# A change to a kernel

A Trainium2 kernel in Tile. Each change is traced through the code before it is run; then its result is given, and at the end why.

## The inputs

The reference program's inputs, by name, type and shape:

~~~text
x: float32 [64, 32, 512]
itok_B_0_15: int32 [64]
itok_B_6_15: int32 [64]
itok_Bx16_0_63: int32 [64, 16]
itok_B_207_1644: int32 [64]
L0_cond_weights: float32 [16, 32, 32]
L1_cond_base_weight: float32 [512, 512]
L1_cond_base_bias: float32 [512]
L1_cond_lora_A_w: float32 [32, 16, 512]
L1_cond_lora_B_w: float32 [32, 512, 16]
L2_cond_Wq: float32 [4096, 512]
L2_cond_Wk: float32 [1024, 512]
L2_cond_Wv: float32 [1024, 512]
L2_cond_Wo: float32 [512, 4096]
L2_cond_q_norm_w: float32 [128]
L2_cond_k_norm_w: float32 [128]
L2_cond_k_cache: float32 [64, 32, 8, 128]
L2_cond_v_cache: float32 [64, 32, 8, 128]
L3_cond_weights: float32 [16, 32, 32]
~~~

## The kernel

This version passes the check below. Parts that the changes do not touch are left out, as marked.

~~~python
import math
from contextlib import ExitStack
import numpy as np
import concourse.bass as bass
import concourse.tile as tile
from concourse import mybir
from concourse._compat import with_exitstack
from concourse.masks import make_identity
F32 = mybir.dt.float32
I32 = mybir.dt.int32
AF = mybir.ActivationFunctionType
ALU = mybir.AluOpType
AX = mybir.AxisListType
PSUM = bass.MemoryType.PSUM
# ... lines 15 to 23 left out
P = 128
B, S, HID = 64, 32, 512
NT = B * S // P
NB = P // S
NC = HID // P
D = 128
HK, REP = 8, 4
NPAIR = HK // 2
NG = 2
KG = HK // NG
L = 512
LA = L + S
PAGES, PSIZE = 64, 32
NPP = L // PSIZE
# ... lines 38 to 71 left out
):
    nc = tc.nc
    def across(ap, n):
        return bass.AP(tensor=ap.tensor, offset=ap.offset, ap=[[0, P], [1, n]])
# ... lines 76 to 84 left out
    wpool = ctx.enter_context(tc.tile_pool(name="weights", bufs=1))
# ... lines 86 to 90 left out
    same = const.tile([P, P], F32, name="same")
# ... lines 92 to 116 left out
    table = ints_sb[:, I_TABLE : I_TABLE + B * NC]
# ... lines 118 to 132 left out
    w_sb = {}
    def load_kv_weights(g, kind, i, queue=nc.sync):
        if i == 0:
            w_sb[kind] = wpool.tile(
                [P, NC, KG * D], F32, name=f"w{'kv'[kind]}{g}", tag=f"w{kind}"
            )
        queue.dma_start(
            out=w_sb[kind][:, :, i * 2 * D : (i + 1) * 2 * D],
            in_=wkv[2 * g + i][:, :, kind * 2 * D : (kind + 1) * 2 * D],
        )
    def load_q_weights(g, k, i, queue=nc.sync):
        if i == 0:
            w_sb["q", k] = wpool.tile([P, NC, REP * D], F32, name=f"wq{g}_{k}", tag=f"w{2 + k}")
        part = slice(i * NC // 2, (i + 1) * NC // 2)
        queue.dma_start(out=w_sb["q", k][:, part], in_=wq[KG * g + k][:, part])
    def load_o_weights(k, i, queue=nc.sync):
        if i == 0:
            tag = f"w{(1, 0, 2, 3, 4, 5, 6, 7)[k]}"
            w_sb["o", k] = wpool.tile([P, REP, HID], F32, name=f"wo{k}", tag=tag)
        part = slice(i * REP // 2, (i + 1) * REP // 2)
        queue.dma_start(out=w_sb["o", k][:, part], in_=wo[k][:, part])
    x_dram = [dram.tile([P, HID], F32, name=f"x_{t}") for t in range(NT)]
    xT_dram = [dram.tile([P, NC, P], F32, name=f"xT_{t}") for t in range(NT)]
    xS_dram = [dram.tile([P, 2, NC, P], F32, name=f"xS_{p}") for p in range(NT // 2)]
    rot_dram = [dram.tile([P, 4, D], F32, name=f"rot_{t}") for t in range(NT)]
    kT_dram = [dram.tile([PAGES, D, KG * PSIZE], F32, name=f"kT_{g}") for g in range(NG)]
    v_dram = [dram.tile([PAGES * PSIZE, KG * D], F32, name=f"v_{g}") for g in range(NG)]
    vn_dram = [
        [dram.tile([P, KG * D], F32, name=f"vn_{g}_{t}") for t in range(NT)] for g in range(NG)
    ]
    o_dram = [
        [dram.tile([P, KG * REP, P], F32, name=f"o_{g}_{t}") for t in range(NT)] for g in range(NG)
    ]
    with ExitStack() as l2:
        proj = ExitStack()
        proj_pool = proj.enter_context(tc.tile_pool(name="proj", bufs=1, side="right"))
        first = ExitStack()
        first_pool = first.enter_context(tc.tile_pool(name="first", bufs=1, side="right"))
        start = ExitStack()
        start_pool = start.enter_context(tc.tile_pool(name="start", bufs=1, side="right"))
        front_pool = l2.enter_context(tc.tile_pool(name="front", bufs=1))
        ps_s = l2.enter_context(tc.tile_pool(name="ps_s", bufs=1, space=PSUM))
        ps_t = l2.enter_context(tc.tile_pool(name="ps_t", bufs=1, space=PSUM))
        ps_m = l2.enter_context(tc.tile_pool(name="ps_m", bufs=1, space=PSUM))
        ps_a = first.enter_context(tc.tile_pool(name="ps_a", bufs=1, space=PSUM))
        room = {}
# ... lines 179 to 181 left out
        steps = [(g, t) for g in range(NG) for t in range(NT)]
        units = [(s, j) for s in range(len(steps)) for j in range(NB)]
        lo, hi = slice(0, NC // 2), slice(NC // 2, NC)
        class Turn:
            def __init__(self, g, c, pool, bufs):
                self.g, self.c, self.pool, self.bufs = g, c, pool, bufs
                self.first = 2 * g * PAGES * PSIZE + c * P
                self.rows = pool.tile([P, 2, 2 * D], F32, name="page_rows", bufs=bufs[0])
                nc.sync.dma_start(out=self.rows, in_=self.cached(0))
            def cached(self, what):
                return bass.AP(
                    tensor=kv_cache.tensor,
                    offset=kv_cache.offset + self.first * 4 * D + what * 2 * D,
                    ap=[[4 * D, P], [PAGES * PSIZE * 4 * D, 2], [1, 2 * D]],
                )
            def turn(self):
                if self.g:
                    self.ps = room["o"].tile([P, HID], F32, name="pageT_ps", tag="o3")
                else:
                    self.ps = ps_s.tile([P, 2 * HID], F32, name="s_ps")
                for k in range(KG):
                    nc.tensor.transpose(
                        self.ps[:, k * P : (k + 1) * P],
# ... lines 205 to 207 left out
            def keep(self):
                self.turned = self.pool.tile(
                    [P, 4, KG, PSIZE], F32, name="page_T", bufs=self.bufs[1]
                )
                nc.scalar.copy(
                    self.turned, self.ps[:, :HID].rearrange("d (k p s) -> d p k s", k=KG, p=4)
                )
            def store(self):
# ... lines 216 to 225 left out
        def angles():
            raw_of = {}
            for name, src in (("q", q_norm), ("k", k_norm)):
                raw_of[name] = start_pool.tile([P, 2, D // 2], F32, name=f"{name}_raw")
                nc.sync.dma_start(
                    out=raw_of[name].rearrange("p a b -> p (a b)"), in_=across(src, D)
                )
            freq = start_pool.tile([P, D // 2], F32, name="freq")
            nc.sync.dma_start(out=freq, in_=across(inv_freq, D // 2))
# ... lines 235 to 240 left out
            trig = w_sb["trig"] = wpool.tile([P, 2, NT, D // 2], F32, name="trig", tag="w8")
            first_two = wpool.tile([P, 2, NT, D // 2], F32, name="angles", tag="w6")
            last_two = wpool.tile([P, 2, n], F32, name="rests", tag="w7")
# ... lines 244 to 264 left out
            nc.vector.tensor_scalar(turns, turns, ROUND, None, ALU.subtract)
# ... lines 266 to 279 left out
            for name, scale in (("q", -SCALE * ROOT), ("k", ROOT)):
                raw = raw_of[name]
                for what in ("cos", "sin"):
                    norm_w[name, what] = start_pool.tile(
                        [P, 2, D // 2], F32, name=f"{name}_{what}"
# ... lines 285 to 289 left out
        def rotary(t):
            rot = start_pool.tile([P, 4, D], F32, name="rot", bufs=2)
            for i, (name, what) in enumerate(
                (("q", "cos"), ("q", "sin"), ("k", "cos"), ("k", "sin"))
            ):
                nc.vector.tensor_tensor(
                    rot[:, i, :].rearrange("p (a b) -> p a b", a=2),
                    w_sb["trig"][:, ("cos", "sin").index(what), t, :]
                    .unsqueeze(1)
                    .to_broadcast([P, 2, D // 2]),
                    norm_w[name, what],
# ... lines 301 to 303 left out
        def store_rotary(t):
            nc.sync.dma_start(out=rot_dram[t], in_=rot_of.pop(t))
        class First:
            def __init__(self, t):
                self.t = t
                self.x = first_pool.tile([P, HID], F32, name="x_sb", bufs=5)
                nc.sync.dma_start(out=self.x, in_=x[t * P : (t + 1) * P, :])
            def fetch(self):
                self.rows = first_pool.tile([P, S], F32, name="mix_rows", bufs=2)
                gather(self.rows, w0, cond_rows[:, self.t : self.t + 1])
                if self.t % 2 == 0:
                    at = slice(self.t // 2, self.t // 2 + 1)
                    lora["a"] = first_pool.tile([P, HID], F32, name="a_rows")
                    gather(lora["a"], lora_a, lora["rows"][:, at])
                    lora["b"] = first_pool.tile([P, HID], F32, name="b_rows", bufs=2)
                    gather(lora["b"], lora_b, lora["rows"][:, at])
                self.b_rows = lora["b"]
            def diagonal(self):
                self.diag = first_pool.tile([P, NB, S], F32, name="mix_diag", bufs=2)
# ... lines 323 to 328 left out
            def mix(self):
                self.ps = ps_a.tile([P, HID], F32, name="mix_ps", tag="mix")
                nc.tensor.matmul(
                    self.ps,
# ... lines 333 to 337 left out
            def add(self):
                nc.vector.tensor_tensor(self.x, self.ps, self.x, ALU.add)
            def bias(self):
                nc.gpsimd.tensor_tensor(self.x, self.x, lora["bias"], ALU.add)
            def turn(self, src, name, tag):
                self.ps_of_turn = ps_a.tile([P, NC, P], F32, name=f"{name}_ps", tag=tag)
                for c in range(NC):
# ... lines 345 to 347 left out
            def turn_a(self):
                self.turn(lora["a"], "aT", "to")
            def keep_a(self):
                lora["aT"] = first_pool.tile([P, NC, P], F32, name="aT")
                nc.scalar.copy(lora["aT"], self.ps_of_turn)
            def turn_x(self):
                self.turn(self.x, "x1T", "tx")
            def keep_x(self):
                self.xT = first_pool.tile([P, NC, P], F32, name="x1T", bufs=2)
                nc.scalar.copy(self.xT, self.ps_of_turn)
            def ranks(self):
                self.h = ps_a.tile([P, P], F32, name="h_ps", tag="tx")
                for c in range(NC):
                    nc.tensor.matmul(
                        self.h,
                        lhsT=lora["aT"][:, c, :],
                        rhs=self.xT[:, c, :],
                        start=(c == 0),
                        stop=(c == NC - 1),
                    )
            def own_ranks(self):
                self.hT = first_pool.tile([P, P], F32, name="hT", bufs=2)
                nc.vector.tensor_tensor(self.hT, self.h, lora["mask"][self.t % 2], ALU.mult)
            def linear(self, chunks):
                if chunks[0] == 0:
                    self.ps = ps_a.tile([P, HID], F32, name="l1_ps", tag="l")
                for c in chunks:
                    nc.tensor.matmul(
                        self.ps,
                        lhsT=self.xT[:, c, :] if c < NC else self.hT,
                        rhs=lora["base"][:, c, :] if c < NC else self.b_rows,
                        start=(c == 0),
                        stop=(c == NC),
# ... lines 381 to 383 left out
            def keep_out(self):
                p, i = divmod(self.t, 2)
                pool = first_pool if p else proj_pool
                name = "ab"[i]
                self.x2T = pool.tile([P, NC, P], F32, name=f"x_{name}")
                nc.scalar.copy(self.x2T, self.ps_of_turn)
                if p == 0:
                    pair_of[0].x[name] = self.x2T
            def sums(self):
                p = self.t // 2
                pool = first_pool if p else proj_pool
                a, b = first_of[self.t - 1].x2T, self.x2T
                s = pool.tile([P, NC, P], F32, name="x_12")
                nc.vector.tensor_tensor(s[:, lo], b[:, lo], b[:, hi], ALU.add)
                nc.vector.tensor_tensor(s[:, hi], s[:, lo], a[:, lo], ALU.subtract)
                r = pool.tile([P, NC, P], F32, name="x_34")
                nc.vector.tensor_tensor(r[:, lo], a[:, lo], b[:, lo], ALU.subtract)
                nc.vector.tensor_tensor(r[:, hi], a[:, hi], s[:, hi], ALU.subtract)
# ... lines 402 to 406 left out
            def store(self):
# ... lines 408 to 411 left out
        lora = {}
        last_scores = []
        def own_ranks(i):
            mask_i = first_pool.tile([P, P], I32, name=f"mask_i{i}")
            nc.gpsimd.iota(
                mask_i, pattern=[[-RANK, NB], [0, S]], base=-i * P // 2, channel_multiplier=1
            )
            low = small.tile([P, P], F32, name="mask_low", bufs=1)
            mask = first_pool.tile([P, P], F32, name=f"lora_mask{i}")
# ... lines 421 to 424 left out
        class Step:
            def __init__(self, s):
                self.g, self.t = steps[s]
                self.qT = {}
        class Pair:
            def __init__(self, i):
# ... lines 431 to 435 left out
                self.steps = []
                for j in (0, 1):
                    s = step_of[2 * i + j] = Step(2 * i + j)
                    self.steps.append(s)
            def load(self, name):
# ... lines 441 to 446 left out
                self.x[name] = proj_pool.tile([P, NC, P], F32, name=f"x_{name}")
                nc.sync.dma_start(out=self.x[name], in_=src)
            def load_rotary(self):
                for i, step in enumerate(self.steps):
                    step.rot = proj_pool.tile([P, 4, D], F32, name=f"rot_{i}")
                    nc.sync.dma_start(out=step.rot, in_=rot_dram[step.t])
        class Plain:
            def __init__(self, pair, i, kind):
                self.pair, self.i, self.kind = pair_of[pair], i, kind
                self.step = self.pair.steps[i]
            def project(self, c):
                if c == 0:
                    self.ps = ps_m.tile([P, HID], F32, name="proj_ps", tag="m")
                nc.tensor.matmul(
                    self.ps,
                    lhsT=self.pair.x["ab"[self.i]][:, c, :],
                    rhs=w_sb[self.kind][:, c, :],
                    start=(c == 0),
                    stop=(c == NC - 1),
                )
            def take_values(self):
                self.v = proj_pool.tile([P, KG * D], F32, name="v_rows")
                nc.scalar.copy(self.v, self.ps)
            def store_values(self):
                nc.sync.dma_start(out=vn_dram[self.step.g][self.step.t], in_=self.v)
            def take_keys(self, norm):
                norm.raw = proj_pool.tile([P, REP, D], F32, name="raw", bufs=6)
                nc.scalar.copy(norm.raw, self.ps.rearrange("p (h d) -> p h d", h=REP))
        def block_sum(b, what):
            if (what, b) == (3, 0):
                for i, tag in ((2, 7), (1, 6), (4, 8)):
                    w_sb["sum", i] = None
            if what != 3 and w_sb["sum", what] is None:
                w_sb["sum", what] = wpool.tile(
                    [P, 2, NC // 2, REP * D], F32, name=f"sum{what}", tag=f"w{ {1: 6, 2: 7, 4: 8}[what]}"
                )
            w = blocks(b)
            a, op, b = {
                3: ("22", ALU.subtract, "3"),
                2: ("3", ALU.add, "11"),
                1: ("22", ALU.subtract, "2"),
                4: ("21", ALU.subtract, "2"),
            }[what]
            nc.vector.tensor_tensor(w[str(what)], w[a], w[b], op)
        def blocks(b):
            even, odd = w_sb["q", 2 * b], w_sb["q", 2 * b + 1]
            found = {"11": even[:, lo], "21": even[:, hi], "3": odd[:, lo], "22": odd[:, hi]}
            for i in (1, 2, 4):
                if w_sb["sum", i] is not None:
                    found[str(i)] = w_sb["sum", i][:, b]
            return found
        class Block:
            ORDER = (
                ("a", lo, "11"),
                ("a", hi, "21"),
                ("12", hi, "2"),
                ("12", lo, "1"),
                ("34", hi, "22"),
                ("34", lo, "3"),
                ("b", hi, "4"),
            )
            def __init__(self, pair, b):
                self.pair, self.b = pair_of[pair], b
            def project(self, i, c):
                x, half, w = self.ORDER[i]
                if c == 0:
                    self.ps = ps_m.tile([P, HID], F32, name="proj_ps", tag="m")
                nc.tensor.matmul(
                    self.ps,
                    lhsT=self.pair.x[x][:, half][:, c, :],
# ... lines 517 to 522 left out
            def add(self, dst, src):
                nc.vector.tensor_tensor(
                    dst, self.ps.rearrange("p (h d) -> p h d", h=REP), src, ALU.add
                )
            def take(self, i, norm):
                if i == 0:
                    self.u = self.new()
                    nc.scalar.copy(self.u, self.ps.rearrange("p (h d) -> p h d", h=REP))
                elif i == 1:
                    norm.raw = self.new()
                    self.add(norm.raw, self.u)
                elif i == 2:
                    self.add(self.u, self.u)
                elif i == 3:
                    self.v = self.new()
                    self.add(self.v, self.u)
                elif i == 4:
                    norm.raw = self.new()
                    self.add(norm.raw, self.v)
                elif i == 5:
# ... lines 543 to 548 left out
        class Norm:
            def __init__(self, pair, i, k=None):
                self.i, self.step, self.k = i, pair_of[pair].steps[i], k
# ... lines 552 to 558 left out
            def power(self):
# ... lines 560 to 568 left out
            def straight(self):
                which = 2 if self.k is None else 0
# ... lines 571 to 577 left out
            def swapped(self):
                which = 3 if self.k is None else 1
                self.b = proj_pool.tile([P, REP, D], F32, name="rot_b", tag="sq", bufs=2)
                half = D // 2
                for i in (0, 1):
                    nc.vector.tensor_tensor(
                        self.b[:, :, i * half : (i + 1) * half],
                        self.raw[:, :, (1 - i) * half : (2 - i) * half],
                        self.step.rot[:, which, i * half : (i + 1) * half]
                        .unsqueeze(1)
                        .to_broadcast([P, REP, half]),
# ... lines 589 to 592 left out
            def turn(self):
                if "o" in room:
                    self.tp = room["o"].tile([P, REP, P], F32, name="head_ps", tag="o3")
# ... lines 596 to 599 left out
            def keep(self):
                if self.k is None:
                    dst = front_pool.tile([P, NB, KG, S], F32, name="kT_new", bufs=3)
                    self.step.kT_new = dst
                else:
                    dst = front_pool.tile(
                        [P, NB, REP, S], F32, name=f"qT_{self.i}", bufs=(4, 6)[self.i]
                    )
                    self.step.qT[self.k] = dst
                nc.scalar.copy(
                    dst.rearrange("p j h s -> p h j s"),
                    self.tp.rearrange("p h (j s) -> p h j s", j=NB),
                )
        class Unit:
            def __init__(self, u):
                self.u = u
                self.s, self.j = units[u]
# ... lines 617 to 624 stand in the diff
                        ints_sb[i * S : i * S + 1, at : at + NC],
                        engines=[SP],
                        min_val=0,
                        max_val=PAGES - 1,
                        skip_runtime_bounds_check_because="a page table holds pages of the cache",
                    )
                    for c in range(NC):
                        nc.sync.dma_start(
                            out=self.kT[:, c * (NPP // NC) + i].rearrange("p k s -> p (k s)"),
                            in_=kT_dram[g][bass.ds(page[c], 1)].rearrange("a d f -> (a d) f"),
                        )
                self.b, self.v = b, []
            def fetch_values(self):
                at = slice(self.b * NC + len(self.v), self.b * NC + len(self.v) + 1)
                v = room["v"].tile([P, KG * D], F32, name="v_sb", bufs=8)
                gather(v, v_dram[self.g][:, :], v_rows[:, at])
                self.v.append(v)
            def mask(self):
                self.pen = room["attn"].tile([P, LA], F32, name="pen")
# ... lines 644 to 646 left out
            def fetch_new(self):
                self.v_new = room["v"].tile([P, D], F32, name="v_new", bufs=3)
# ... lines 649 to 654 left out
            def begin(self):
                nc.scalar.copy(
                    self.kT[:, NPP].rearrange("p k s -> p (k s)"),
                    step_of[self.s].kT_new[:, self.j].rearrange("p k s -> p (k s)"),
                )
                self.new = room["attn"].tile([P, KG, S], F32, name="p_new")
                self.sm, self.total, self.pT, self.o_ps = {}, {}, {}, {}
            def scores(self, k):
                q = step_of[self.s].qT[k][:, self.j].rearrange("p h s -> p (h s)")
                ps = ps_s.tile([P, 2 * HID], F32, name="s_ps")
                last_scores[:] = [ps]
                first, n1 = HID - CUT, CUT // PSIZE
                nc.tensor.matmul(
                    ps[:, first:HID], lhsT=q, rhs=self.kT[:, :n1, k, :], start=True, stop=True
                )
                nc.tensor.matmul(
                    ps[:, HID : first + LA], lhsT=q, rhs=self.kT[:, n1:, k, :], start=True, stop=True
                )
                sm = self.sm[k] = room["attn"].tile([P, LA], F32, name="sm", bufs=3)
                top = small.tile([P, 1], F32, name="top")
                nc.vector.tensor_tensor_reduce(
                    out=sm,
                    in0=ps[:, first : first + LA],
# ... lines 678 to 685 left out
                nc.scalar.activation(sm, sm, AF.Exp, bias=top, scale=-1.0, accum_out=total)
# ... lines 687 to 692 left out
            def flip_new(self):
                if last_scores:
                    ps = last_scores.pop()[:, :P]
                else:
                    ps = ps_s.tile([P, 2 * HID], F32, name="s_ps")[:, :P]
                nc.tensor.transpose(ps, self.new.rearrange("p k s -> p (k s)"), ident)
                self.pT_new = room["attn"].tile([P, P], F32, name="pT_new")
                nc.scalar.copy(self.pT_new, ps)
            def flip(self, k):
                ps = ps_t.tile([P, NC, P], F32, name="pT_ps", tag="t")
                for c in range(NC):
                    nc.tensor.transpose(ps[:, c, :], self.sm[k][:, c * P : (c + 1) * P], ident)
                pT = self.pT[k] = room["attn"].tile([P, NC, P], F32, name="pT")
                nc.vector.tensor_copy(pT, ps)
            def values(self, k):
                if k == 0:
                    self.o_three = room["o"].tile([P, KG - 1, HID], F32, name="o_ps", tag="o")
                    self.o_ps = {i: self.o_three[:, i, :P] for i in range(KG - 1)}
                elif k == KG - 1:
                    self.o_ps[k] = room["o"].tile([P, HID], F32, name="o_ps3", tag="o3")[:, :P]
                for c in range(NC):
# ... lines 714 to 720 left out
            def values_new(self):
                for k in range(KG):
                    rows_k = slice(k * S, (k + 1) * S)
                    nc.tensor.matmul(
                        self.o_ps[k],
                        lhsT=self.v_new[rows_k, :],
                        rhs=self.pT_new[rows_k, :],
                        start=False,
                        stop=True,
                    )
            def finish(self):
                if self.j == 0:
                    oT_of[self.s] = room["attn"].tile([P, KG * REP, P], F32, name="oT", bufs=1)
                dst = oT_of[self.s].rearrange("p (k h) s -> p k h s", k=KG)[
                    :, :, :, self.j * S : (self.j + 1) * S
                ]
                nc.scalar.copy(
                    dst[:, KG - 1], self.o_ps[KG - 1].rearrange("p (h s) -> p h s", h=REP)
                )
                nc.scalar.copy(
                    dst[:, : KG - 1],
# ... lines 742 to 748 stand in the diff
        def run(slot, where):
            for do, args in plan.pop((slot, where), ()):
                do(*args)
        step_of, pair_of, unit_of, turn_of, first_of = {}, {}, {}, {}, {}
        oT_of, rot_of = {}, {}
        pieces = []
        busy = {}
        turning = set()
        def norm_piece(slot):
            if not pieces or pieces[0][0] > slot or busy.get(slot, 0) >= 2:
                return
            busy[slot] = busy.get(slot, 0) + 1
            _, piece, norm = pieces.pop(0)
            piece()
            if norm:
                slot += 1
                while slot in turning or (slot - VLAG) % KG == KG - 1:
# ... lines 766 to 769 left out
        def begin_norm(slot, norm):
            at(slot, "act", norm.squares)
            at(slot + 1, "power", norm.power)
            for piece in (norm.scale, norm.straight, norm.swapped, norm.sum):
                pieces.append((slot + 2, piece, norm if piece == norm.sum else None))
        def begin_plain(pair, i, kind, slots):
            part = Plain(pair, i, kind)
            for c, slot in enumerate(slots):
                at(slot, "pe", part.project, c)
            last = slots[-1]
            if kind:
                at(last, "act", part.take_values)
                at(last, "store", part.store_values)
            else:
                norm = Norm(pair, i)
                at(last, "act", part.take_keys, norm)
                at(last, "pe", begin_norm, last, norm)
        def begin_block(pair, b, slots):
            block = Block(pair, b)
            for i in range(7):
                for c in (0, 1):
                    at(slots[2 * i + c], "pe", block.project, i, c)
                last = slots[2 * i + 1]
                norm = None
                if i in (1, 4, 5, 6):
                    norm = Norm(pair, i // 5, 2 * b + (i in (4, 5)))
                    at(last, "pe", begin_norm, last, norm)
                at(last, "act" if i == 0 else "dve", block.take, i, norm)
                busy[last] = busy.get(last, 0) + (0, 1, 1, 1, 1, 2, 1)[i]
        def call(table, key, name, *args):
            getattr(table[key], name)(*args)
        def make(table, key, what, *args, **kw):
            table[key] = what(*args, **kw)
        WINDOW = 2 * SLOTS
        AHEAD = 1
        n_pairs = len(steps) // 2
        for i in range(n_pairs):
            home = WINDOW * (i - 1) - AHEAD
            g, p = divmod(i, NT // 2)
            if i == 0:
                at(home - 10, "fetch", make, pair_of, 0, Pair, 0)
            for w, name in ((23, "a"), (27, "12"), (30, "34"), (31, "b")):
                if i + 1 < n_pairs:
                    if name == "a":
                        at(home + w, "store", make, pair_of, i + 1, Pair, i + 1)
                    at(home + w, "store", call, pair_of, i + 1, "load", name)
            at(home + 6, "fetch", call, pair_of, i, "load_rotary")
            w = home
            for kind, j, slots in (
                (1, 0, (0, 0, 1, 2)),
                (1, 1, (3, 3, 4, 5)),
                (0, 0, (6, 6, 7, 8)),
                (0, 1, (9, 9, 10, 10)),
            ):
                slots = [home + w for w in slots]
                at(slots[0], "fetch", begin_plain, i, j, kind, slots)
            for b, slots in enumerate(
                (
                    (11, 11, 12, 13, 14, 14, 15, 16, 17, 17, 18, 19, 20, 20),
                    (21, 22, 23, 23, 24, 25, 26, 26, 27, 28, 29, 29, 30, 31),
                )
            ):
                slots = [home + w for w in slots]
                at(slots[0], "fetch", begin_block, i, b, slots)
            if p == 0:
                sums = [(b, what) for b in (0, 1) for what in (3, 2, 1, 4)]
                for w, one in zip((5, 6, 7, 9, 10, 11, 12, 13), sums):
                    at(home + w, "dve", block_sum, *one)
            if p == NT // 2 - 1:
                if g == NG - 1:
                    loads = [(load_o_weights, k) for k in range(2 * KG)]
# ... lines 841 to 849 stand in the diff
        n = KG * len(units)
        begin = -WINDOW - AHEAD - 10
        ready = -6
# ... lines 853 to 863 stand in the diff
            at(home, "turn", call, *f, "turn_x")
# ... lines 865 to 874 stand in the diff
            at(home + 5, "store", call, *f, "store")
            if t % 2:
                at(home + 5, "dve", call, *f, "sums")
                at(home + 6, "store", call, *f, "store_sums")
            home = SLOTS * t + 9
            turning.add(home)
            at(home - 6, "fetch", lambda t: make(turn_of, t, Turn, 1, t, room["pages"], (1, 1)), t)
            at(home, "turn", call, turn_of, t, "turn")
            at(home, "keep", call, turn_of, t, "keep")
            at(home + 1, "store", call, turn_of, t, "store")
# ... lines 885 to 900 stand in the diff
            at(KG * u - 1, "fetch", call, unit_of, u, "fetch_new")
# ... lines 902 to 949 stand in the diff
            new, k = None, i % KG
            if 0 <= i < n:
                new = unit_of[i // KG]
                new.scores(k)
            if LAG <= i < n + LAG:
                turned = unit_of[(i - LAG) // KG]
                turned.flip((i - LAG) % KG)
            run(i, "pe")
            run(i, "power")
            norm_piece(i)
            if LAG <= i < n + LAG and (i - LAG) % KG == KG - 1:
                turned.flip_new()
            run(i, "turn")
            if i >= VLAG:
                old = unit_of[(i - VLAG) // KG]
                old.values((i - VLAG) % KG)
                if (i - VLAG) % KG == KG - 1:
                    old.values_new()
                    at(i, "act", old.finish)
                    if old.j == NB - 1:
                        at(i + 1, "store", old.store)
            if new:
                new.divide(k)
            run(i, "dve")
            norm_piece(i)
            norm_piece(i)
            run(i, "keep")
            run(i, "act")
            run(i, "store")
        with tc.manual_schedule(engines=ENGINES):
            adapt_sb = first_pool.tile([P, NT // 2], I32, name="adapt_sb")
            for i in (0, 1):
                nc.sync.dma_start(
                    out=adapt_sb[i * P // 2 : (i + 1) * P // 2, :],
                    in_=bass.AP(
                        tensor=ints.tensor,
                        offset=ints.offset + I_ADAPT + i,
                        ap=[[2 * N_INT, P // 2], [2, NT // 2]],
# ... lines 988 to 1012 stand in the diff
                    nc.gpsimd.iota(key_i, pattern=[[1, LA]], base=0, channel_multiplier=0)
                    nc.vector.tensor_copy(key_f, key_i)
                    nc.vector.memset(key_f[:, L:], -BIG)
                    v_rows = rows_of(const, "v_rows", table, B * NC, PSIZE, lane32_f)
            assert next(more, "end") == "end"
            for i in range(begin + 11, n + VLAG):
                if i == ready - 1:
                    start.close()
                    room["kT"] = l2.enter_context(tc.tile_pool(name="kT", bufs=2))
                if i == -2:
                    first.close()
                    pages = ExitStack()
                    room["pages"] = pages.enter_context(
                        tc.tile_pool(name="pages", bufs=1, side="right")
                    )
                    room["v"] = l2.enter_context(tc.tile_pool(name="v", bufs=2))
                    room["attn"] = l2.enter_context(tc.tile_pool(name="attn", bufs=2))
                    room["o"] = l2.enter_context(tc.tile_pool(name="ps_o", bufs=1, space=PSUM))
                if i == SLOTS * NT + 8:
                    pages.close()
                if i == n - 27:
                    assert not pieces
                    proj.close()
                    o_pools.append(
                        ctx.enter_context(tc.tile_pool(name="o_first", bufs=1, side="right"))
                    )
                slot(i)
            run(n + VLAG, "store")
        assert not plan and not pieces, plan
    with ExitStack() as l3:
        sums = l3.enter_context(tc.tile_pool(name="sums", bufs=1))
        pool = l3.enter_context(tc.tile_pool(name="out", bufs=1))
        psum = l3.enter_context(tc.tile_pool(name="out_ps", bufs=2, space=PSUM))
        HALF = HID // 2
        def block(g, half):
            cols = slice(half * HALF, (half + 1) * HALF)
            return [w_sb["o", KG * g + k][:, :, cols] for k in range(KG)]
        def new_block(name):
            w = sums.tile([P, KG, REP, HALF], F32, name=name)
            return [w[:, k] for k in range(KG)]
        def combine(dst, a, b, op):
            for d, p, q in zip(dst, a, b):
                nc.vector.tensor_tensor(d, p, q, op)
        def product(o, w):
            ps = psum.tile([P, HID], F32, name="out_ps", tag="p", bufs=6)
            for i in range(KG * REP):
                nc.tensor.matmul(
                    ps[:, :HALF],
                    lhsT=o[:, i, :],
                    rhs=w[i // REP][:, i % REP, :],
                    start=(i == 0),
                    stop=(i == KG * REP - 1),
                )
            return ps[:, :HALF]
        def add(dst, a, b):
            nc.vector.tensor_tensor(dst, a, b, ALU.add)
        w11, w_3, w21, w22 = block(0, 0), block(0, 1), block(1, 0), block(1, 1)
        lo, hi = slice(0, HALF), slice(HALF, HID)
        def mixed(t, x3, diag):
            ps = psum.tile([P, HID], F32, name="mix_ps")
            nc.tensor.matmul(
                ps, lhsT=diag.rearrange("p j c -> p (j c)"), rhs=x3, start=True, stop=True
            )
            y = pool.tile([P, HID], F32, name="y", bufs=2)
            add(y, ps, x3)
            nc.sync.dma_start(out=out[t * P : (t + 1) * P, :], in_=y)
        with tc.manual_schedule(engines=ENGINES):
            waiting = []
            for pair in range(NT // 2):
                t = 2 * pair
                names = ("a11", "a12", "a21", "a22")
                if pair:
                    a11, a12, a21, a22 = [
                        (pool if pair % 2 and name < "a2" else o_pools[0]).tile(
                            [P, KG * REP, P], F32, name="o_in", tag=name
                        )
                        for name in names
                    ]
                    for i, o in enumerate((a11, a12, a21, a22)):
# ... lines 1092 to 1124 stand in the diff
                add(x3[1][:, hi], x3[1][:, hi], p17)
                p_3 = product(a12, w22)
                add(x3[0][:, hi], p_3, x3[0][:, hi])
                p_6 = product(a11, w_2)
                for part in (x3[1][:, lo], x3[1][:, hi], x3[0][:, hi]):
                    add(part, p_6, part)
                p_5 = product(a21, w_1)
                add(x3[1][:, hi], p_5, x3[1][:, hi])
                add(x3[0][:, hi], p_5, x3[0][:, hi])
                diag = [channel_diagonal(pool, w3, t + i) for i in (0, 1)]
                p_4 = product(a22, w_4)
                add(x3[1][:, lo], p_4, x3[1][:, lo])
                waiting = [(t + i, x3[i], diag[i]) for i in (0, 1)]
            for at_last in waiting:
                mixed(*at_last)
def kernel(
    x,
# ... lines 1142 to 1159 left out
):
# ... lines 1161 to 1164 left out
    pages = np.asarray(itok_Bx16_0_63).reshape(B * NC, P // PSIZE)
    ints = np.concatenate(
        [
# ... lines 1168 to 1171 left out
            np.repeat(pages.T, PSIZE, axis=0),
# ... lines 1173 to 1175 left out
    def contraction_first(w, n, width):
        return np.asarray(w).reshape(n, width, NC, P).transpose(0, 3, 2, 1)
    def by_pair(cache):
        return np.asarray(cache).reshape(PAGES * PSIZE, NPAIR, 2 * D).transpose(1, 0, 2)
    arrays = {
# ... lines 1181 to 1184 left out
        "base_w": contraction_first(L1_cond_base_weight, 1, HID)[0],
        "base_b": np.asarray(L1_cond_base_bias),
# ... lines 1187 to 1199 left out
        / np.power(np.float32(THETA), np.arange(0, D, 2, dtype=np.float32) / np.float32(D)),
# ... lines 1201 to 1207 left out
    args.append(nc.dram_tensor("out", (B * S, HID), F32, kind="ExternalOutput").ap())
# ... lines 1209 to 1212 left out
~~~

## The check

Each version is built for the chip and then run in the instruction-level simulator with its race detector on. The run must end, and the outputs must be finite and agree with the reference within bounds. A version can fail by a data race, a semaphore race, a deadlock, NaN or inf, wrong values, a read of memory that it has not written, or a refusal by the build. The simulator fills memory that was never written with NaN and refuses most reads of bytes that still belong to an earlier tile. Tile gives a tile its slot at its first write; tiles of one tag take their slots in the order in which the code first writes them, while other ready work may be reordered; a deadlock over slots is found when the kernel is built.

## Change 1, to the kernel above

~~~diff
--- before.py
+++ after.py
@@ -617,8 +617,7 @@
                 g, t = steps[self.s]
                 self.g, self.t = g, t
                 b = t * NB + self.j
-                pool, tag = (wpool, "w8") if self.u in spare else (room["kT"], "kT")
-                self.kT = pool.tile([P, NPP + 1, KG, PSIZE], F32, name="kT", tag=tag)
+                self.kT = room["kT"].tile([P, NPP + 1, KG, PSIZE], F32, name="kT")
                 at = I_TABLE + b * NC
                 for i in range(NPP // NC):
                     _, page = nc.values_load_multi_w_load_instructions(
@@ -742,7 +741,8 @@
                     self.o_three[:, :, :P].rearrange("p k (h s) -> p k h s", h=REP),
                 )
             def store(self):
-                nc.sync.dma_start(out=o_dram[self.g][self.t], in_=oT_of.pop(self.s))
+                queue = nc.sync if self.s < len(steps) - 3 else nc.gpsimd
+                queue.dma_start(out=o_dram[self.g][self.t], in_=oT_of.pop(self.s))
         plan = {}
         def at(slot, where, do, *args):
             plan.setdefault((slot, where), []).append((do, args))
@@ -841,9 +841,7 @@
                 else:
                     loads = [(load_kv_weights, g + 1, k) for k in (1, 0)]
                     loads += [(load_q_weights, g + 1, k) for k in range(KG)]
-                places = [6, 11, 21, 23, 32, 34, 36, 38]
-                if g == NG - 1:
-                    places[-1] += 4
+                places = [6, 11, 21, 23, 32, 34] + ([27, 25] if g == NG - 1 else [36, 38])
                 for w, load in zip(places, loads):
                     for j in (0, 1):
                         at(home + w + j, "store", *load, j, nc.gpsimd)
@@ -853,11 +851,11 @@
         for t in range(NT):
             home = -WINDOW - AHEAD - 6 + 2 * t
             f = [first_of, t]
-            at(home - 5 if t > 4 else begin + t // 2, "fetch", make, *f, First, t)
+            at(home - 5 if t > 1 else begin, "fetch", make, *f, First, t)
             at(max(begin, home - 4), "pool", call, *f, "fetch")
             at(home - 2, "dve", call, *f, "diagonal")
             at(home - 1, "pe", call, *f, "mix")
-            at(home - 1, "dve", call, *f, "add")
+            at(home - 1, "power", call, *f, "add")
             if t % 2 == 0:
                 at(home - 1, "turn", call, *f, "turn_a")
                 at(home - 1, "keep", call, *f, "keep_a")
@@ -865,10 +863,10 @@
             at(home, "keep", call, *f, "keep_x")
             at(home + 1, "pool", call, *f, "bias")
             at(home + 1, "pe", call, *f, "ranks")
-            at(home + 1, "dve", call, *f, "own_ranks")
+            at(home + 1, "power", call, *f, "own_ranks")
             at(home + 2, "pe", call, *f, "linear", (0, 1, 2))
             at(home + 3, "pe", call, *f, "linear", (3, 4))
-            at(home + 3, "dve", call, *f, "add")
+            at(home + 3, "power", call, *f, "add")
             at(home + 4, "store", call, *f, "store_x")
             at(home + 4, "turn", call, *f, "turn_out")
             at(home + 4, "keep", call, *f, "keep_out")
@@ -885,16 +883,14 @@
         for c in range(NT):
             home = -27 + c
             key = -1 - c
-            at(home - 3 if c > 3 else begin + 2, "fetch", make, turn_of, key, Turn, 0, c, start_pool, (4, 2))
+            at(home - 3 if c > 3 else begin + 8, "fetch", make, turn_of, key, Turn, 0, c, start_pool, (4, 2))
             at(home, "turn", call, turn_of, key, "turn")
             at(home, "keep", call, turn_of, key, "keep")
             at(home + 1, "store", call, turn_of, key, "store")
-            at(begin + 11 + c // 2, "dve", rotary, c)
-            at(begin + 11 + c // 2, "store", store_rotary, c)
-        spare = range(len(units) - 6, len(units), 3)
+            at(begin + 11 + c, "dve", rotary, c)
+            at(begin + 11 + c, "store", store_rotary, c)
         for u in range(len(units)):
-            early_by = u >= spare[0]
-            at(KG * (u - 1 - early_by) if u else ready, "fetch", make, unit_of, u, Unit, u)
+            at(KG * (u - 1) if u else ready, "fetch", make, unit_of, u, Unit, u)
             at(KG * (u - 1) + 1 if u else -1, "pool", call, unit_of, u, "mask")
             for c in range(NC):
                 at(KG * u - 1 + c, "pool", call, unit_of, u, "fetch_values")
@@ -902,48 +898,66 @@
             at(KG * u - 2, "act", call, unit_of, u, "begin")
         early = {}
         o_pools = []
-        def fetch_o(name, g, t, i):
+        def early_tile(name):
+            pool, tag = (wpool, "w8") if name == "a11" else (o_pools[0], "a11" if name == "s3" else name)
+            early[name] = pool.tile([P, KG * REP, P], F32, name="o_in", tag=tag)
+        def fetch_o(name, i):
             if i == 0:
-                pool, tag = (o_pools[0], name) if name else (wpool, "w7")
-                early[name] = pool.tile([P, KG * REP, P], F32, name="o_in", tag=tag)
+                early_tile(name)
             part = slice(i * KG * REP // 2, (i + 1) * KG * REP // 2)
+            g, t = int(name[2]) - 1, int(name[1]) - 1
             nc.gpsimd.dma_start(out=early[name][:, part], in_=o_dram[g][t][:, part])
+        def early_sum(dst, a, b, op, i):
+            if dst not in early:
+                early_tile(dst)
+            part = slice(i * KG * REP // 2, (i + 1) * KG * REP // 2)
+            dst, a, b = [early[name][:, part] for name in (dst, a, b)]
+            nc.vector.tensor_tensor(dst, a, b, op)
         def third_weights(k):
             dst = w_sb["o", k][:, :, HID // 2 :]
             nc.vector.tensor_tensor(dst, w_sb["o", KG + k][:, :, HID // 2 :], dst, ALU.subtract)
-        def early_product(key, name, i):
+        def early_product(name, operand, group, half, i):
             if i == 0:
-                early[key] = ps_m.tile([P, HID], F32, name="proj_ps", tag="m")
-            group = KG * (key[0] == "p2")
+                early[name] = ps_m.tile([P, HID], F32, name="proj_ps", tag="m")
+            columns = slice(half * HID // 2, (half + 1) * HID // 2)
             nc.tensor.matmul(
-                early[key][:, : HID // 2],
-                lhsT=early[name][:, i, :],
-                rhs=w_sb["o", group + i // REP][:, i % REP, : HID // 2],
+                early[name][:, : HID // 2],
+                lhsT=early[operand][:, i, :],
+                rhs=w_sb["o", group * KG + i // REP][:, i % REP, columns],
                 start=(i == 0),
                 stop=(i == KG * REP - 1),
             )
-        def early_keep(key):
-            ps = early[key]
-            early[key] = o_pools[0].tile([P, HID // 2], F32, name=f"{key[0]}_{key[1]}")
-            nc.scalar.copy(early[key], ps[:, : HID // 2])
+        def early_keep(name):
+            ps = early[name]
+            early[name] = o_pools[0].tile([P, HID // 2], F32, name=name)
+            nc.scalar.copy(early[name], ps[:, : HID // 2])
         home = n - 33
-        for key, name, g, fetches, begins, over in (
-            (("p1", 1), None, 0, -5, 0, 8),
-            (("p1", 2), "a21", 0, 6, 9, 8),
-            (("p1", 0), "a11", 0, 9, 17, 8),
-            (("p2", 0), "a12", 1, 13, 25, 11),
+        for name, slots in (
+            ("a11", (-1, 0)),
+            ("a21", (6, 7)),
+            ("a12", (8, 9)),
+            ("a22", (11, 12)),
         ):
-            for i in (0, 1):
-                at(home + fetches + i, "store", fetch_o, name, g, 2 * key[1], i)
+            for i, w in enumerate(slots):
+                at(home + w, "store", fetch_o, name, i)
+        for what, begins, over in (
+            (("p1", "a11", 0, 0), 2, 10),
+            (("p2", "a12", 1, 0), 12, 12),
+            (("p7", "s3", 0, 1), 24, 12),
+        ):
             for i in range(KG * REP):
-                at(home + begins + i * over // (KG * REP), "pe", early_product, key, name, i)
-            at(home + begins + over - 1, "act", early_keep, key)
-        for i in (0, 1):
-            at(home + 18 + i, "store", fetch_o, "a22", 1, 1, i)
-            at(home + 20 + i, "store", fetch_o, "a21", 0, 1, i)
-        home = n - 24
+                at(home + begins + i * over // (KG * REP), "pe", early_product, *what, i)
+            at(home + begins + over - 1, "act", early_keep, what[0])
         for k in range(KG):
-            at(home + 19 + k, "dve", third_weights, k)
+            at(home + 12 + k, "dve", third_weights, k)
+        for what, slots in (
+            (("s3", "a11", "a21", ALU.subtract), (17, 19)),
+            (("a21", "a21", "a22", ALU.add), (21, 22)),
+            (("a11", "a21", "a11", ALU.subtract), (24, 26)),
+            (("a12", "a12", "a11", ALU.subtract), (28, 30)),
+        ):
+            for i, w in enumerate(slots):
+                at(home + w, "dve", early_sum, *what, i)
         def slot(i):
             run(i, "fetch")
             run(i, "pool")
@@ -988,25 +1002,24 @@
                     ),
                 )
             lora["rows"] = rows_of(first_pool, "lora_rows", adapt_sb, NT // 2, RANK, lane16_f)
+            lora["base"] = first_pool.tile([P, NC, HID], F32, name="base_sb")
+            lora["bias"] = first_pool.tile([P, HID], F32, name="bias_sb")
             slot(begin)
             more = angles()
             next(more)
-            lora["base"] = first_pool.tile([P, NC, HID], F32, name="base_sb")
-            nc.sync.dma_start(out=lora["base"], in_=base_w)
-            lora["bias"] = first_pool.tile([P, HID], F32, name="bias_sb")
-            nc.sync.dma_start(out=lora["bias"], in_=across(base_b, HID))
+            nc.gpsimd.dma_start(out=lora["base"], in_=base_w)
+            nc.gpsimd.dma_start(out=lora["bias"], in_=across(base_b, HID))
+            for j in (0, 1):
+                at(begin + 6, "store", load_kv_weights, 0, 1, j)
+                at(begin + 8, "store", load_kv_weights, 0, 0, j)
+            for c in range(2 * KG):
+                at(begin + 9 + c, "store", load_q_weights, 0, c // 2, c % 2)
             for i in range(begin + 1, begin + 11):
                 slot(i)
                 if i == begin + 2:
                     lora["mask"] = [own_ranks(0), own_ranks(1)]
                 for _ in range(2 if i > begin + 2 else 0):
                     next(more, None)
-                c = i - begin - 1
-                if c < 2:
-                    for j in (0, 1):
-                        load_kv_weights(0, 1 - c, j)
-                elif c < 10:
-                    load_q_weights(0, (c - 2) // 2, c % 2)
                 if i == begin + 5:
                     nc.vector.tensor_copy(seq_f, ints_sb[:, I_SEQ : I_SEQ + B])
                     key_i = start_pool.tile([P, LA], I32, name="key_i")
@@ -1092,33 +1105,34 @@
                         nc.sync.dma_start(out=o, in_=o_dram[i % 2][t + i // 2])
                 else:
                     a11, a12, a21, a22 = [early[name] for name in names]
-                s3 = wpool.tile([P, KG * REP, P], F32, name="s3", tag="w8")
                 x3 = [pool.tile([P, HID], F32, name="x3", bufs=4) for _ in (0, 1)]
                 for i in (0, 1):
                     nc.sync.dma_start(out=x3[i], in_=x_dram[t + i])
-                p1 = early.get(("p1", pair))
-                if p1 is None:
+                if pair:
                     p_1 = product(a11, w11)
                     p1 = pool.tile([P, HALF], F32, name="p1")
                     nc.scalar.copy(p1, p_1)
-                nc.vector.tensor_tensor(s3, a11, a21, ALU.subtract)
-                add(a21, a21, a22)
-                nc.vector.tensor_tensor(a11, a21, a11, ALU.subtract)
+                    s3 = wpool.tile([P, KG * REP, P], F32, name="s3", tag="w8")
+                    nc.vector.tensor_tensor(s3, a11, a21, ALU.subtract)
+                    add(a21, a21, a22)
+                    nc.vector.tensor_tensor(a11, a21, a11, ALU.subtract)
+                else:
+                    p1 = early["p1"]
                 for at_last in waiting:
                     mixed(*at_last)
                 add(x3[0][:, lo], x3[0][:, lo], p1)
                 add(x3[0][:, hi], x3[0][:, hi], p1)
-                p_2 = early.get(("p2", pair))
-                if p_2 is None:
+                if pair:
                     p_2 = product(a12, w21)
-                nc.vector.tensor_tensor(a12, a12, a11, ALU.subtract)
-                add(x3[0][:, lo], p_2, x3[0][:, lo])
-                p_7 = product(s3, w_3)
-                if pair == 0:
+                    nc.vector.tensor_tensor(a12, a12, a11, ALU.subtract)
+                    p_7 = product(s3, w_3)
+                else:
+                    p_2, p_7 = early["p2"], early["p7"]
                     w_1, w_2, w_4 = new_block("w_1"), new_block("w_2"), new_block("w_4")
                     combine(w_2, w_3, w11, ALU.add)
                     combine(w_1, w22, w_2, ALU.subtract)
                     combine(w_4, w21, w_2, ALU.subtract)
+                add(x3[0][:, lo], p_2, x3[0][:, lo])
                 p17 = pool.tile([P, HALF], F32, name="p17")
                 add(p17, p_7, p1)
                 add(x3[1][:, lo], x3[1][:, lo], p17)
~~~

### Trace

1. The diff, hunk by hunk.
 - Unit: the `spare` placement of kT in wpool tag "w8" goes; every kT uses `room["kT"]`, bufs=2.
 - `Unit` neighbour `store`: the o_dram stores of the last three steps move to the gpsimd queue.
 - Weight places for the last g: k=6 at home+27, k=7 at home+25 (tags w6, w7).
 - First: x loads for t=2..4 come later; the two `add`s and `own_ranks` move from "dve" to "power".
 - Turn loads for c<=3 at begin+8; `rotary`/`store_rotary` move from `begin + 11 + c // 2` to `begin + 11 + c`; `spare` goes.
 - Early output work: a11 in w8, s3 in o_pools tag "a11", products p1, p2, p7 on ps_m tag "m", sums on DVE.
 - Prologue: base and bias loads on gpsimd; kv and q weight loads become "store" entries of the plan.
 - Output stage: pair 0 takes p1, p2, p7 and the sums from `early`.

2. Numbers. NT=16, NB=4, KG=4, 32 steps, 128 units, n=512. SLOTS is left out; NB*KG=16 fits its uses, giving WINDOW=32. begin = -32-1-10 = -43. Pair 0 home = 32*(0-1)-1 = -33, so begin+10 equals that home whatever SLOTS is. Pair 15 home = 447.

3. kT. Unit u is first written at slot 4(u-1), "fetch". Unit u-2 is last read by `scores(3)` at slot 4(u-2)+3 = 4(u-1)-1. With two buffers the slot is free in program order, for u=2 (slot 4 after slot 3) as for u=127. Closed.

4. Do stores on gpsimd race with later readers? The store of step 29 follows its `finish` by one slot, and `oT` has one buffer that the next step's j=0 `finish` writes later. Tile orders the output stage's reads of o_dram by dependency. Early fetches read o_dram[0][0], [0][1], [1][0], [1][1], none of them among the last three steps. No fault.

5. Late weights. Block b=1 of pair 15 uses "2" (w7) at home+24 and 25, "1" (w6) at home+26, "4" (w8) at home+30, 31. The k=7 load starts at home+25 in "store", after "pe" of that slot; k=6 starts at home+27. Both follow the last reader in program order. The a11 fetch into w8 starts at n-34 = 478 = home+31 in "store", again after "pe". 8192 bytes each. Closed by `run(i, "pe")` preceding `run(i, "store")`.

6. Early products. o_pools opens at slot 485; a21 is fetched at 479+6 = 485, after the open. p1 runs 481..490 with its copy at 490, p2 491..502, p7 503..514, so the one "m" tile passes in order. p1 reads the low columns of group 0, loaded by 471; `third_weights` writes the high columns at 491..494; p7 reads them from 503. s3 = a11-a21 at 496 and 498, a21 += a22 at 500, 501, a11 = a21-a11 at 503, 505, a12 -= a11 at 507, 509, after p2's last read at 502. Sixteen matmuls index `i // REP`, `i % REP` as `product` does. The arithmetic agrees with the removed lines. Pair 1's s3 takes w8 after pair 0's `product(a11, w_2)`. Sound.

7. home_t = -39+2t. t=2 is loaded at -40 and gathered at -39; t=3 at -38 and -37; t=0,1 are loaded at -43. `mix` in "pe", `add` in "power", `turn_x` a slot later; `ranks` in "pe", `own_ranks` in "power" of the same slot, `linear((3, 4))` two slots later. Writers precede readers. Both operands of each moved add are legal for VectorE: one tensor from PSUM, one from SBUF.

8. Weights at the start. v is loaded at begin+6 = -37, first read at -33. k is loaded at -35, first read at -27. q0 and q1 finish at begin+12 = -31; `block_sum(0, 3)` reads q1 at home+5 = -28. q3 finishes at -27; `block_sum(1, 3)` is at home+10 = -23. All written before use.

9. The trig table. Question: does moving rotary to one t per slot outlive w8? Trig is `w_sb["trig"] = wpool.tile([P, 2, NT, D // 2], F32, name="trig", tag="w8")`, with wpool at bufs=1. `rotary(c)` reads `w_sb["trig"][:, ..., t, :]` on nc.vector. New slots are begin+11+c = home+1+c: c=0 at -32, c=8 at -24, c=15 at -17.

10. The next tile of w8 is the sum for what=4: `tag=f"w{ {1: 6, 2: 7, 4: 8}[what]}"`. The list `sums` is (0,3),(0,2),(0,1),(0,4),..., zipped with 5, 6, 7, 9. So `block_sum(0, 4)` runs at home+9 = -24 in "dve". There `w_sb["sum", 4]` is None, set so by (3, 0), so it makes the w8 tile and writes it with `nc.vector.tensor_tensor(w[str(what)], ...)`.

11. Before the change the last rotary (c=15) was at home+1+7 = home+8, one slot ahead of that write. Now c=9..15 stand at home+10..home+16, behind it on the same engine. The sum tile can take the single w8 slot only when every accessor of trig is done, among them `rotary(9)`, issued later on VectorE. Under `tc.manual_schedule(engines=ENGINES)` the later read cannot pass the waiting write.

12. Can anything let the rotaries go ahead? The whole loop stands inside `tc.manual_schedule(engines=ENGINES)`, and the slot phases fix the order of VectorE's instructions. Nothing shown copies trig elsewhere: rotary names `w_sb["trig"]` on each call. The cycle is: sum-4 write waits for trig's release; the release waits for rotary 9..15; these wait behind the sum-4 write.

13. Weighing. The early output work, the riskiest-looking part, closes. The w8 cycle holds by slot numbers relative to home, independent of SLOTS. The forecast is a deadlock over the w8 slot, found when the kernel is built; the remaining doubt is whether the builder may move rotary ahead.

Verdict before the run: it deadlocks (chance of passing: 6 in 100).

### Result

The version deadlocked.

~~~text
DeadlockException: Deadlock detected!
Tile sum4_899 (needed by I-900, InstTensorTensor from kernel.py::490) is waiting for a slot of tag 'w8' of pool 'weights' (bufs=1); all of that tag's slots are held by trig_314.
Tile x_a_966 (needed by I-967, InstTensorCopy from kernel.py::389) is waiting for a slot of tag 'x_a' (without tag= or offset=, a tile's tag is its name) of pool 'first' (bufs=1); all of that tag's slots are held by x_a_766.
If the tiles on a line above must be live at the same time, raise bufs= for their tag or give some of them another tag.
  line 1223, in kernel: with tile.TileContext(nc) as tc:
~~~

## Trying a fix

Steps 9 to 12 found this: `trig_314` holds the one `w8` buffer, `sum4_899` at slot -24 wants it, and rotaries 9 to 15 stand behind. The `x_a` line follows from it: sums for t=5 share slot -24, behind `block_sum(0, 4)`. Rotaries must end by -25.

~~~diff
--- before.py
+++ after.py
@@ -888,6 +888,6 @@
             at(home, "keep", call, turn_of, key, "keep")
             at(home + 1, "store", call, turn_of, key, "store")
-            at(begin + 11 + c, "dve", rotary, c)
-            at(begin + 11 + c, "store", store_rotary, c)
+            at(begin + 11 + c // 2, "dve", rotary, c)
+            at(begin + 11 + c // 2, "store", store_rotary, c)
         for u in range(len(units)):
             at(KG * (u - 1) if u else ready, "fetch", make, unit_of, u, Unit, u)
~~~

Sixteen rotaries now take slots -32 to -25, two in each, so every read of `trig` precedes the `w8` write at -24, and the sums for t=5 can free `x_a`. Each slot fills two `rot` buffers and stores both, as the passing version did. Space does not change. The remaining risk is a fault in the later loads, the early products or the gpsimd stores that the deadlock hid; recounting the slots showed none. Chance of passing: 86 in 100.

The patched version passed the check.

The run confirms that, with `rotary` and `store_rotary` back at `begin + 11 + c // 2`, the build ends and the check passes; the patched version was not run on a chip. The patch cures the fault and gives up the spread of one rotary per slot. "Rotaries 9 to 15" leaves out `rotary(8)`, also at -24 behind the sum. "Must end by -25" holds only while `block_sum(0, 4)` stays at home+9; its first reader is at home+20.

## Why change 1 failed

The rule that decides the case: where `tc.manual_schedule` fixes an engine's order, the next tile of a one-slot tag must not be first written ahead of the old tile's last reader on the same engine, because that write waits for the release, the release waits for the reader, and the reader waits behind the write. It comes from the message and from `bufs=1` of pool `weights`.

Before the change, `begin + 11 + c // 2` put the last rotary at home+8, one slot ahead of the sum at home+9. Within slot -24 the pair loop registers its calls first, so `rotary(8)` is behind the sum as well.

On a chip. The build stops while the instructions are being ordered, so no program exists and nothing reaches a chip.

The trace in hindsight. Steps 9 to 11 decided it, with the true cause. Step 11's "c=9..15" and step 12's "rotary 9..15" do stand behind the write, but the count is short by one: `rotary(8)` is also at slot -24, registered after `block_sum(0, 4)`, so 8 to 15 wait, eight calls. Step 12 rested on how `manual_schedule` keeps order, which no printed line shows; the deadlock bears out that order, and settles step 13's doubt over moving rotary ahead. The slot numbers of the early products recount correctly: p1 481 to 490, p2 491 to 502, p7 503 to 514. The trace did not reach the message's `x_a` line. It named no second fault, and the patched version showed none.

To carry over. When a change delays the readers of a tile in a one-slot tag, list every later tile of that tag and check that its first write still comes after the last reader in the engine's order, counting the registration order within a shared slot.
